# A change to a kernel

A Trainium2 kernel in raw Bass. Each change is traced through the code before it is run; then its result is given, and at the end why.

## The inputs

From the reference program:

~~~python
kernel_name = 'mk_decoder_postln_d1_seqx_r8_c02a98'
~~~

The reference program's inputs, by name, type and shape:

~~~text
x: float32 [16, 128, 256]
ctx_2048: float32 [16, 128, 256]
mask_SxS2_bc0: bool [128, 128]
mask_BxS2_bk0: bool [16, 128]
L0_attn_wq_a: float32 [256, 192]
L0_attn_q_a_ln_w: float32 [192]
L0_attn_wq_b: float32 [192, 3072]
L0_attn_wkv_a: float32 [256, 128]
L0_attn_kv_a_ln_w: float32 [64]
L0_attn_wkv_b: float32 [64, 4096]
L0_attn_wo: float32 [2048, 256]
L0_xattn_Wq: float32 [256, 256]
L0_xattn_bq: float32 [256]
L0_xattn_Wk: float32 [64, 256]
L0_xattn_bk: float32 [64]
L0_xattn_Wv: float32 [64, 256]
L0_xattn_bv: float32 [64]
L0_xattn_Wo: float32 [256, 256]
L0_xattn_bo: float32 [256]
L0_ffn_w_router: float32 [256, 8]
L0_ffn_w_fc: float32 [8, 256, 256]
L0_ffn_w_proj: float32 [8, 256, 256]
~~~

## The kernel

This version passes the check below. Parts that the changes do not touch are left out, as marked.

~~~python
from contextlib import ExitStack
import numpy as np
import concourse.bass as bass
from concourse import mybir
F32 = mybir.dt.float32
F32R = mybir.dt.float32r
BF16 = mybir.dt.bfloat16
U8 = mybir.dt.uint8
U32 = mybir.dt.uint32
ALU = mybir.AluOpType
ACT = mybir.ActivationFunctionType
AX = mybir.AxisListType
B, S, D = 16, 128, 256
KT_D = D // 128
H, QL, KL, DR, DN, DV = 16, 192, 64, 64, 128, 128
QB = QL - 128
HC = 4
NCA = H // HC
XH, G, HD = 32, 8, 8
NCX = XH // HC
HALF = G // 2
SLOT = HALF * HD
E, TOPK = 8, 2
TC = 4
NCH = B // TC
NPX = 4
BIG = 1e30
MLA_SCALE = float((DN + DR) ** -0.5)
XAT_SCALE = float(HD ** -0.5)
RMS_EPS, LN_EPS = 1e-6, 1e-5
def decoder_layer(nc, io):
    with ExitStack() as ctx:
        def sb(name, shape, dt=F32):
            return ctx.enter_context(nc.sbuf_tensor(name, shape, dt))
        def ps(name):
            return ctx.enter_context(nc.psum_tensor(name, [128, 512], F32))
        def sem(name):
            return ctx.enter_context(nc.semaphore(name))
        def f32(t):
            return t.bitcast(F32)
        x2_hbm = nc.dram_tensor("x2_hbm", (B, S, D), F32).ap()
# ... lines 42 to 54 left out
        with nc.sbuf_tensor("stage1", [128, 4096], F32) as stage1:
# ... lines 56 to 62 left out
        with nc.sbuf_tensor("WQh", [128, 2, H, 128], F32R) as WQh:
# ... lines 64 to 68 left out
        VO = sb("VO", [128, H // 2, D])
# ... lines 70 to 96 left out
        KT = sb("KT", [128, 128])
# ... lines 98 to 100 left out
        QT = sb("QT", [128, HC * 128])
# ... lines 102 to 122 left out
        QX = sb("QX", [128, NCX, 128], F32R)
        KX = sb("KX", [128, 2, HALF, 128], F32R)
# ... lines 125 to 141 left out
        def loaded(name, shape, dt=F32):
            return setup_only.enter_context(nc.sbuf_tensor(name, shape, dt))
# ... lines 144 to 195 left out
        a_aT = sem("a_aT")
# ... lines 197 to 203 left out
        p_s = sem("p_s")
# ... lines 205 to 266 left out
        def there(i):
            return not isinstance(i, int) or 0 <= i < B
        def have(eng, s, i, per, k):
            if there(i):
                eng.wait_ge(s, i * per + k)
        def freed(eng, s, i, per, k):
            have(eng, s, i - 1, per, k)
        def mla_chunk(j, c):
            return j + c // NCA, c % NCA
        def xat_chunk(x, c):
            return x + c // NCX, c % NCX
        def pipeline(eng, step):
            for j in range(-1, LOOP_FROM):
                step(j)
            with eng.Fori(LOOP_FROM, B - 2) as j:
                step(j)
            for j in range(B - 2, B + 3):
                step(j)
        def phase_b_begins(j, n):
            return isinstance(j, int) and (j, n) == (B, 0)
        def early_expert(j, n):
            e = (j - B) * NCA + n - 1 if isinstance(j, int) else -1
            return [e] if 0 <= e < E else []
        def first(c):
            return isinstance(c, int) and c == 0
        def final(c):
            return isinstance(c, int) and c == NCH - 1
        def prepare_at(c):
            return E - 1 if first(c) else E - 3
        def route_at(c):
            return E - 1 if first(c) else E - 2
        def chunks(eng, expert):
            with eng.Fori(1, NCH - 1) as c:
                for e in range(E):
                    expert(c, e)
            for e in range(E):
                expert(NCH - 1, e)
        def earlier(eng, s, c, per, k):
            if not first(c) or k > 0:
                eng.wait_ge(s, c * per + k)
        LOOP_FROM = 4
        N_CONST, N_LO = 12, 4
        F_V, F_LN, F_AC = 13, 3 * TC, TC * E
        n_setup = 18
        SETUP = 16 * n_setup
# ... lines 312 to 314 left out
            def bc(ap, n):
                return ap.partition_broadcast(128)
# ... lines 317 to 330 left out
            def load_xT(i):
                freed(sp, a_xs, i, 2, 2)
                sp.dma_start(xT[:], io["xT"][:, :, bass.ds(i * S, S)]).then_inc(d_x, 16)
            def load_x_res(i):
                freed(sp, v_l1, i, 3, 1)
                sp.dma_start(x_res[:], io["x"][i]).then_inc(d_xr, 16)
            def load_ctx(i):
                freed(sp, b_xs, i, 2, 1)
                freed(sp, w_xs, i, 2, 1)
                sp.dma_start(ctxT[:], io["ctxT"][:, :, bass.ds(i * S, S)]).then_inc(d_c, 16)
            def load_pad(i):
                freed(sp, w_cm, i, 1, 1)
                sp.dma_start(pad8[:], io["padmask"][i].partition_broadcast(128)).then_inc(d_p, 16)
            def store_x2(i):
                have(sp, w_x2, i, 1, 1)
                sp.dma_start(x2_hbm[i], x2[:]).then_inc(d_x2, 16)
            def step(j):
                if phase_b_begins(j, 0): load_chunk(0)
                if isinstance(j, int) and j == B + 1: load_chunk(1)
                if there(j + 2): load_xT(j + 2)
                if there(j): load_x_res(j)
                if there(j - 3): store_x2(j - 3)
                if there(j): load_ctx(j)
                if there(j): load_pad(j)
                if isinstance(j, int) and j == -1:
                    sp.wait_ge(s_p, 2 * NCA)
                    sp.dma_start(wfc, io["wfc"]).then_inc(wf_ld, 16)
                    sp.dma_start(wpj, io["wpj"]).then_inc(wf_ld, 16)
            def load_chunk(c):
                if not first(c):
                    sp.wait_ge(f_ac, c * F_AC + (TC - F_AC))
                sp.wait_ge(d_x2, 16 * min(B, TC * (c + 1)) if isinstance(c, int) else 16 * B)
                sp.dma_start(x2c[:], x2_hbm[bass.ds(c * TC, TC)].rearrange("t p d -> p t d")).then_inc(f_ld, 16)
            def store_chunk(c):
                sp.wait_ge(f_ln, c * F_LN + F_LN)
                sp.dma_start(io["out"][bass.ds(c * TC, TC)].rearrange("t p d -> p t d"), y3[:]).then_inc(f_st, 16)
# ... lines 367 to 375 left out
        def _(pe):
# ... lines 377 to 398 left out
            def split_matmul(out, terms):
                for k, (w, m) in enumerate(terms):
                    last = pe.matmul(out, w, m, start=(k == 0), stop=(k == len(terms) - 1))
                return last
# ... lines 403 to 409 left out
            def mla_latents_T(i):
                have(pe, g_qk, i, 3, 3)
                have(pe, v_qk, i, 5, 5)
                freed(pe, v_qT, i, NCA, NCA)
                pe.transpose(qb[:, 0:128], qn[:, 0:128], ident[:])
                pe.transpose(qb[:, 128:256], qn[:, 128:256], ident[:])
                pe.transpose(qb[:, 256:384], kvn[:], ident[:]).then_inc(p_aT, 1)
            def mla_query(i, n):
                if n == 0:
                    have(pe, a_aT, i, 3, 3)
                    have(pe, v_aT, i, 1, 1)
                else:
                    have(pe, v_qT, i, NCA, n)
                hs = slice(HC * n, HC * n + HC)
                split_matmul(qb[:], [(qAh[:], WQh[:, 0, hs, :]), (qAh[:], WQl[:, 0, hs, :]), (qAl[:], WQh[:, 0, hs, :]),
                                     (qBs[:], WQh[:, 1, hs, :]), (qBs[:], WQl[:, 1, hs, :])]).then_inc(p_q, 1)
            def mla_query_T(i, n):
                have(pe, g_rp, i, 2 * NCA, 2 * n + 2)
                for j in range(HC):
                    last = pe.transpose(qb[:, j * 128:(j + 1) * 128], Qs[:, j, :], ident[:])
                last.then_inc(p_qT, 1)
            def mla_scores(i, n):
                have(pe, v_qT, i, NCA, n + 1)
                if n >= 2:
                    have(pe, a_pT, i, NCA, n - 1)
                else:
                    freed(pe, a_pT, i, NCA, n + 3)
                bank = sa[n % 2]
                for j in range(HC):
                    last = pe.matmul(bank[:, j * 128:(j + 1) * 128], QT[:, j * 128:(j + 1) * 128], KT[:],
                                     start=True, stop=True)
                last.then_inc(p_s, 1)
            def mla_probs_T(i, n):
                have(pe, a_ex, i, NCA, n + 1)
                for j in range(HC):
                    last = pe.transpose(sa[n % 2][:, j * 128:(j + 1) * 128], Pa[:, n % 2, j * 128:(j + 1) * 128], ident[:])
                last.then_inc(p_pT, 1)
            def mla_values(i, n):
                have(pe, a_pT, i, NCA, n + 1)
                if n == 0:
                    have(pe, g_kv, i, 1, 1)
                    freed(pe, v_l1, i, 3, 1)
                elif n == 1:
                    have(pe, a_oT, i, NCA, n)
                    have(pe, v_qk, i + 1, 5, 5)
                else:
                    have(pe, a_oT, i, NCA, n)
                for j in range(HC):
                    last = pe.matmul(ob[:, j * 65:(j + 1) * 65], PTa[:, n % 2, j * 128:(j + 1) * 128], kv[:],
                                     start=True, stop=True)
                last.then_inc(p_pv, 1)
            def mla_out_T(i, n):
                have(pe, v_o, i, NCA, n + 1)
                for k in range(2):
                    last = pe.transpose(ob[:, k * 128:(k + 1) * 128],
                                        Oa[:, 2 * k:2 * k + 2, :].rearrange("p h c -> p (h c)"), ident[:])
                last.then_inc(p_oT, 1)
            def mla_project(i):
                have(pe, a_oT, i, NCA, NCA)
                split_matmul(ob[:, 0:D], [(OTa[:, k, :], VO[:, k, :]) for k in range(H // 2)]).then_inc(p_y, 1)
            def xat_x_T(i):
                have(pe, v_x1, i, 1, 1)
                have(pe, w_l2, i - 2, 3, 1)
                for k in range(KT_D):
                    last = pe.transpose(mb[:, k * 128:(k + 1) * 128], x1[:, k * 128:(k + 1) * 128], ident[:])
                last.then_inc(q_xT, 1)
            def xat_qkv(i):
# ... lines 477 to 484 left out
                last.then_inc(q_qkv, 1)
            def xat_keys_T(i):
                have(pe, b_ar, i, 2, 2)
                have(pe, g_ar, i, 2, 1)
                for k in range(2):
                    last = pe.transpose(mb[:, k * 128:(k + 1) * 128],
                                        karr[:, k].rearrange("p a b c -> p (a b c)"), ident[:])
                last.then_inc(q_kT, 1)
            def xat_queries_T(i, half):
                have(pe, g_ar, i, 2, 2)
                if half == 0:
                    have(pe, w_kx, i, 2, 2)
                else:
                    have(pe, b_qx, i, 2, 1)
                for r in range(HC):
                    last = pe.transpose(mb[:, r * 128:(r + 1) * 128],
                                        qarr[:, half * HC + r].rearrange("p a b -> p (a b)"), ident[:])
                last.then_inc(q_qx, 1)
            def xat_scores(i, n):
                if n == 0:
                    have(pe, w_kx, i, 2, 2)
                    freed(pe, w_ms, i, NCX, NCX)
                else:
                    have(pe, w_ms, i, NCX, n)
                if n % HC == 0:
                    have(pe, b_qx, i, 2, n // HC + 1)
                pe.matmul(sx[0][:], QX[:, n, :], KX[:, n // HC].rearrange("p g s -> p (g s)"), start=True, stop=True)\
                  .then_inc(q_s, 1)
            def xat_probs_T(i, n):
                have(pe, b_ex, i, NCX, n + 1)
                if n == 0:
                    freed(pe, b_pT, i, NCX, NCX)
                else:
                    have(pe, b_pT, i, NCX, n)
                for j in range(HC):
                    last = pe.transpose(sx[1][:, j * 128:(j + 1) * 128], Px[:, n % NPX, j * 128:(j + 1) * 128], ident[:])
                last.then_inc(q_pT, 1)
            def xat_values(i, n):
                have(pe, b_pT, i, NCX, n + 1)
                if n == 0:
                    have(pe, g_vx, i, 1, 1)
                    freed(pe, w_o, i, 3, 3)
                for j in range(HC):
                    c = (n * HC + j) * (HD + 1)
                    last = pe.matmul(xo[:, c:c + HD + 1], PTx[:, n % 2, j * 128:(j + 1) * 128],
                                     vx[:, (n // HC) * HALF + j, :], start=True, stop=True)
                last.then_inc(q_pv, 1)
            def xat_out_T(i):
                have(pe, w_o, i, 3, 3)
                have(pe, b_qx, i + 1, 2, 2)
                for k in range(KT_D):
                    last = pe.transpose(mb[:, k * 128:(k + 1) * 128],
                                        Ox[:, k * 16:(k + 1) * 16, :].rearrange("p h c -> p (h c)"), ident[:])
                last.then_inc(q_oT, 1)
            def xat_project(i):
                have(pe, b_oT, i, 1, 1)
                have(pe, w_oT, i, 1, 1)
                terms = []
                for k in range(KT_D):
                    terms += [(OTxh[:, k, :], xwh[:, k, 384:640]), (OTxh[:, k, :], xwl[:, k, 384:640]),
                              (OTxl[:, k, :], xwh[:, k, 384:640])]
                split_matmul(mb[:, 0:D], terms).then_inc(q_y, 1)
            def piece(x, c):
                if c + 3 != NCX and there(xat_chunk(x, c + 3)[0]): xat_scores(*xat_chunk(x, c + 3))
                if there(xat_chunk(x, c + 1)[0]): xat_probs_T(*xat_chunk(x, c + 1))
                if there(x): xat_values(x, c)
            def step(j):
                for n in range(NCA):
                    if phase_b_begins(j, n): prepare_T(0)
                    if n == NCA - 1 and there(j - 1): xat_scores(j - 1, 0)
                    if there(mla_chunk(j, n + 1)[0]): mla_scores(*mla_chunk(j, n + 1))
                    if n == 0 and there(j - 1): mla_project(j - 1)
                    if n == 2 and there(j + 1): mla_latents_T(j + 1)
                    piece(j - 2, 2 * n)
                    if n == 0 and there(j - 3): xat_out_T(j - 3)
                    if n == 1 and there(j - 1): xat_x_T(j - 1)
                    if n == 3 and there(j - 1): xat_queries_T(j - 1, 1)
                    if there(mla_chunk(j, n + 2)[0]): mla_query(*mla_chunk(j, n + 2))
                    if n == 2 and there(j - 1): xat_keys_T(j - 1)
                    if there(j): mla_values(j, n)
                    piece(j - 2, 2 * n + 1)
                    if n == 0 and there(j - 3): xat_project(j - 3)
                    if n == 1 and there(j - 1): xat_qkv(j - 1)
                    if there(j): mla_out_T(j, n)
                    if there(mla_chunk(j, n + 2)[0]): mla_query_T(*mla_chunk(j, n + 2))
                    if there(mla_chunk(j, n + 1)[0]): mla_probs_T(*mla_chunk(j, n + 1))
                    if n == 0 and there(j + 1): mla_latents(j + 1)
                    if n == 2 and there(j - 1): xat_queries_T(j - 1, 0)
                    if phase_b_begins(j, n): route(0)
                    for e in early_expert(j, n): expert(0, e)
            def prepare_T(c):
                pe.wait_ge(f_ld, c * 16 + 16)
                if isinstance(c, int) and c == 0:
                    pe.wait_ge(a_pT, B * NCA)
                    pe.wait_ge(wf_ok, 2)
                elif isinstance(c, int) and c == 1:
                    pe.wait_ge(b_pT, B * NCX)
                for k in range(KT_D):
                    bank = (sa if isinstance(c, int) and c == 0 else sx)[k]
                    for t in range(TC):
                        last = pe.transpose(bank[:, t * 128:(t + 1) * 128], x2c[:, t, k * 128:(k + 1) * 128], ident[:])
                    last.then_inc(f_T, 1)
            def route(c):
                pe.wait_ge(f_ev, c * KT_D + KT_D)
                if isinstance(c, int) and c == 0:
                    pe.wait_ge(v_qT, B * NCA)
                elif isinstance(c, int) and c == 1:
                    pe.wait_ge(w_l2, B * 3)
                bank = qb if isinstance(c, int) and c == 0 else mb
                for t in range(TC):
                    last = split_matmul(bank[:, t * E:(t + 1) * E],
                                        [(x2T[:, k, t * 128:(t + 1) * 128], wr[:, k, :]) for k in range(KT_D)])
                last.then_inc(f_lg, 1)
            def hidden(c, e):
                if e == 0:
                    pe.wait_ge(f_lo, c * KT_D + KT_D)
                for m in range(2):
                    earlier(pe, f_r, c, 2 * E, 2 * (e - 1) + m + 1)
                    terms = []
                    for k in range(KT_D):
                        w = slice(m * 128, (m + 1) * 128)
                        terms += [(wfch[:, k, e, w], x2Th[:, k, :]), (wfcl[:, k, e, w], x2Th[:, k, :]),
                                  (wfch[:, k, e, w], x2Tl[:, k, :])]
                    split_matmul(sa[m][:], terms).then_inc(f_h, 1)
            def project(c, e):
                if isinstance(c, int) and (c, e) == (0, 0):
                    pe.wait_ge(f_v, 1)
                    pe.wait_ge(v_l1, B * 3)
                pe.wait_ge(f_sq, c * (2 * E) + (2 * e + 2))
                for q in range(2):
                    earlier(pe, f_ac, c, F_AC, (e - 1) * TC + 2 * q + 2)
                    for u in range(2):
                        t = 2 * q + u
                        last = split_matmul((qb, ob)[q][:, u * D:(u + 1) * D],
                                            [(h2[:, e % 2, k, t * 128:(t + 1) * 128], wpj[:, e, k, :]) for k in range(KT_D)])
                    last.then_inc(f_y, 1)
            def expert(c, e):
                if e == 0:
                    if not first(c): project(c - 1, E - 1)
                    hidden(c, 0)
                else:
                    hidden(c, e)
# ... lines 627 to 633 left out
        def _(act):
# ... lines 635 to 650 left out
            def mla_split(i):
                have(act, d_x, i, 16, 16)
                freed(act, p_a, i, 1, 1)
                act.activation(xTh[:], xT[:], ACT.Copy).then_inc(a_xs, 1)
            def mla_squares(i):
                have(act, p_a, i, 1, 1)
                freed(act, g_rs, i, 2, 2)
                act.activation(sqj[:], ob[:, 0:QL], ACT.Square, scale=float(QL ** -0.5), accum_out=ms[:, 0:1]).then_inc(a_sq, 1)
                act.wait_ge(a_sq, i * 2 + 1)
                act.activation(sqj[:, 0:KL], ob[:, QL:QL + KL], ACT.Square, scale=float(KL ** -0.5),
                               accum_out=ms[:, 1:2]).then_inc(a_sq, 1)
            def mla_latents_take(i):
                have(act, p_aT, i, 1, 1)
                act.activation(qAh[:], qb[:, 0:128], ACT.Copy).then_inc(a_aT, 1)
                act.activation(qBs[:], qb[:, 128:256], ACT.Copy).then_inc(a_aT, 1)
                act.activation(KT[:], qb[:, 256:384], ACT.Copy).then_inc(a_aT, 1)
            def mla_query_take(i, n):
                have(act, p_q, i, NCA, n + 1)
                act.activation(Qs[:].rearrange("p h c -> p (h c)"), qb[:], ACT.Copy).then_inc(a_q, 1)
            def mla_exp(i, n):
                have(act, g_sub, i, NCA, n + 1)
                act.activation(Pa[:, n % 2, :], Pa[:, n % 2, :], ACT.Exp, scale=MLA_SCALE).then_inc(a_ex, 1)
            def mla_probs_take(i, n):
                have(act, p_pT, i, NCA, n + 1)
                if n >= 2:
                    have(act, p_pv, i, NCA, n - 1)
                else:
                    freed(act, p_pv, i, NCA, n + 3)
                act.activation(PTa[:, n % 2, :], sa[n % 2][:], ACT.Copy).then_inc(a_pT, 1)
            def mla_out_take(i, n):
                have(act, p_oT, i, NCA, n + 1)
                act.activation(OTa[:, 2 * n:2 * n + 2, :].rearrange("p k t -> p (k t)"), ob[:, 0:256], ACT.Copy)\
                   .then_inc(a_oT, 1)
            def xat_split_ctx(i):
                have(act, d_c, i, 16, 16)
                freed(act, q_qkv, i, 1, 1)
                act.activation(xch[:, 2:4, :], ctxT[:], ACT.Copy).then_inc(b_xs, 1)
            def xat_split_x(i):
                have(act, q_xT, i, 1, 1)
                act.activation(xch[:, 0:2, :].rearrange("p k t -> p (k t)"), mb[:, 0:256], ACT.Copy).then_inc(b_xs, 1)
            def xat_arrange_hi(i):
                have(act, w_qkv, i, 1, 1)
                freed(act, q_qx, i, 2, 2)
                act.activation(qarr[:, :, 0:2, :].bitcast(F32R),
                               qkv[:, 0:256].rearrange("p (n c) -> p n c", n=NCX).unsqueeze(2).to_broadcast([128, NCX, 2, SLOT]),
                               ACT.Copy).then_inc(b_ar, 1)
                act.activation(karr[:, :, :, 0, :].bitcast(F32R),
                               qkv[:, 256:320].rearrange("p (n c) -> p n c", n=2).unsqueeze(2).to_broadcast([128, 2, 2, SLOT]),
                               ACT.Copy).then_inc(b_ar, 1)
            def xat_queries_take(i, half):
                have(act, q_qx, i, 2, half + 1)
                freed(act, q_s, i, NCX, (half + 1) * HC)
                act.activation(QX[:, half * HC:(half + 1) * HC, :].rearrange("p n t -> p (n t)"), mb[:], ACT.Copy)\
                   .then_inc(b_qx, 1)
            def xat_exp(i, n):
                have(act, h_sub, i, NCX, n + 1)
                act.activation(Px[:, n % NPX, :], Px[:, n % NPX, :], ACT.Exp, scale=XAT_SCALE).then_inc(b_ex, 1)
            def xat_probs_take(i, n):
                have(act, q_pT, i, NCX, n + 1)
                if n >= 2:
                    have(act, q_pv, i, NCX, n - 1)
                else:
                    freed(act, q_pv, i, NCX, n + NCX - 1)
                act.activation(PTx[:, n % 2, :], sx[1][:], ACT.Copy).then_inc(b_pT, 1)
            def xat_out_take(i):
                have(act, q_oT, i, 1, 1)
                act.activation(OTxh[:].rearrange("p k t -> p (k t)"), mb[:, 0:256], ACT.Copy).then_inc(b_oT, 1)
            def step(j):
                for n in range(NCA):
                    if phase_b_begins(j, n): prepare_T(0)
                    if n == 2 and there(j + 1): mla_latents_take(j + 1)
                    if there(xat_chunk(j - 2, 2 * n + 1)[0]): xat_probs_take(*xat_chunk(j - 2, 2 * n + 1))
                    if there(xat_chunk(j - 2, 2 * n + 2)[0]): xat_exp(*xat_chunk(j - 2, 2 * n + 2))
                    if n == 0 and there(j - 3): xat_out_take(j - 3)
                    if n == 1 and there(j - 1): xat_split_x(j - 1)
                    if n == 3 and there(j - 1): xat_queries_take(j - 1, 1)
                    if there(mla_chunk(j, n + 2)[0]): mla_query_take(*mla_chunk(j, n + 2))
                    if there(mla_chunk(j, n + 1)[0]): mla_exp(*mla_chunk(j, n + 1))
                    if there(xat_chunk(j - 2, 2 * n + 2)[0]): xat_probs_take(*xat_chunk(j - 2, 2 * n + 2))
                    if there(xat_chunk(j - 2, 2 * n + 3)[0]): xat_exp(*xat_chunk(j - 2, 2 * n + 3))
                    if there(j): mla_out_take(j, n)
                    if n == 1 and there(j - 1): xat_arrange_hi(j - 1)
                    if there(mla_chunk(j, n + 1)[0]): mla_probs_take(*mla_chunk(j, n + 1))
                    if n == 0 and there(j + 1): mla_squares(j + 1)
                    if n == 2 and there(j - 1): xat_queries_take(j - 1, 0)
                    if n == 3 and there(j): xat_split_ctx(j)
                    if n == 3 and there(j + 2): mla_split(j + 2)
                    if phase_b_begins(j, n): route(0)
                    for e in early_expert(j, n): expert(0, e)
            def prepare_T(c):
                for k in range(KT_D):
                    act.wait_ge(f_T, c * KT_D + (k + 1))
                    if k == 0 and not first(c):
                        act.wait_ge(f_lo, c * KT_D)
                    bank = (sa if isinstance(c, int) and c == 0 else sx)[k]
                    act.activation(x2T[:, k, :], bank[:], ACT.Copy).then_inc(f_ev, 1)
            def route(c):
                act.wait_ge(f_v, c * F_V + 3)
                act.activation(p2e[:], dd[:], ACT.Exp).then_inc(f_p2, 1)
            def split(c):
                act.wait_ge(f_ev, c * KT_D + KT_D)
                if not first(c):
                    act.wait_ge(f_h, c * (2 * E))
                for k in range(KT_D):
                    act.activation(x2Th[:, k, :], x2T[:, k, :], ACT.Copy).then_inc(f_hi, 1)
            def expert(c, e):
                if e == 0: split(c)
                for m in range(2):
                    act.wait_ge(f_h, c * (2 * E) + (2 * e + m + 1))
                    earlier(act, f_sq, c, 2 * E, 2 * (e - 1) + m + 1)
                    act.activation(hr[:, m, :], sa[m][:], ACT.Relu).then_inc(f_r, 1)
                if e == prepare_at(c) and not final(c): prepare_T(c + 1)
                if e == E - 1 and not final(c): route(c + 1)
            mla_split(0)
            pipeline(act, step)
            chunks(act, expert)
        @block.vector
        def _(dve):
            dve.memset(mhalf[:], -0.5).then_inc(c_ok, 1)
            dve.memset(zero[:], 0.0).then_inc(c_ok, 1)
            dve.memset(rms_eps[:], RMS_EPS).then_inc(c_ok, 1)
            dve.memset(ln_eps[:], LN_EPS).then_inc(c_ok, 1)
            dve.memset(kv[:, KL:KL + 1], 1.0).then_inc(c_ok, 1)
            dve.memset(vx[:, :, HD:HD + 1], 1.0).then_inc(c_ok, 1)
            dve.wait_ge(d_ld, SETUP)
            dve.tensor_tensor(stage3[:, 0:2048].rearrange("p (h c) -> p h c", c=KL),
                              stage3[:, 0:2048].rearrange("p (h c) -> p h c", c=KL),
                              kvln[:].unsqueeze(1).to_broadcast([128, 2 * H, KL]), ALU.mult).then_inc(c_ok, 1)
            dve.wait_ge(c_ok, N_CONST)
            dve.tensor_tensor(wal[:], wa[:], f32(wah[:]), ALU.subtract).then_inc(c_lo, 1)
            dve.tensor_tensor(xwl[:], xw[:], f32(xwh[:]), ALU.subtract).then_inc(c_lo, 1)
            for k in range(2):
                dve.scalar_tensor_tensor(WQl[:, k, :, 0:DR], wpe[:, k], qln[:, k:k + 1], f32(WQh[:, k, :, 0:DR]),
                                         ALU.mult, ALU.subtract).then_inc(c_lo, 1)
            for n in range(NCA):
                hs = slice(HC * n, HC * n + HC)
                for k in range(2):
# ... lines 788 to 792 left out
            def mla_split(i):
                have(dve, a_xs, i, 2, 1)
                dve.tensor_tensor(xTl[:], xT[:], f32(xTh[:]), ALU.subtract).then_inc(a_xs, 1)
            def mla_normalise(i):
                have(dve, g_rs, i, 2, 2)
                freed(dve, p_aT, i, 1, 1)
                freed(dve, g_qk, i, 3, 3)
                freed(dve, g_kv, i, 1, 1)
                dve.tensor_scalar(qraw[:], ob[:, 128:QL], rstd[:, 0:1], None, ALU.mult).then_inc(v_qk, 1)
                dve.tensor_tensor(kc[:], ob[:, 256:320], cosine[:], ALU.mult).then_inc(v_qk, 1)
                dve.tensor_tensor(ks[:].rearrange("p (a c) -> p a c", a=2),
                                  ob[:, 256:320].rearrange("p (a c) -> p a c", a=2)[:, ::-1, :],
                                  sine[:].rearrange("p (a c) -> p a c", a=2), ALU.mult).then_inc(v_qk, 1)
                dve.tensor_scalar(qn[:, 0:128], ob[:, 0:128], rstd[:, 0:1], None, ALU.mult).then_inc(v_qk, 1)
                dve.tensor_scalar(kvn[:, 64:128], ob[:, QL:QL + KL], rstd[:, 1:2], None, ALU.mult).then_inc(v_qk, 1)
            def mla_latents_lo(i):
                have(dve, a_aT, i, 3, 3)
                dve.tensor_tensor(qAl[:], qb[:, 0:128], f32(qAh[:]), ALU.subtract).then_inc(v_aT, 1)
            def mla_rotate_sine(i, n):
                have(dve, a_q, i, NCA, n + 1)
                if n > 0:
                    have(dve, g_rp, i, 2 * NCA, 2 * n)
                else:
                    freed(dve, g_rp, i, 2 * NCA, 2 * NCA)
                dve.tensor_tensor(rsin[:].rearrange("p h (a c) -> p h a c", a=2),
                                  Qs[:, :, 0:DR].rearrange("p h (a c) -> p h a c", a=2)[:, :, ::-1, :],
                                  sine[:].rearrange("p (a c) -> p a c", a=2).unsqueeze(1).to_broadcast([128, HC, 2, DR // 2]),
                                  ALU.mult).then_inc(v_rp, 1)
            def mla_query_T_take(i, n):
# ... lines 822 to 826 left out
                dve.tensor_copy(QT[:], qb[:]).then_inc(v_qT, 1)
            def mla_max(i, n):
                have(dve, p_s, i, NCA, n + 1)
                masked = Pa[:, n % 2, :].rearrange("p (h s) -> p h s", h=HC)
                dve.tensor_tensor(masked, sa[n % 2][:].rearrange("p (h s) -> p h s", h=HC),
                                  causal[:].unsqueeze(1).to_broadcast([128, HC, 128]), ALU.add).then_inc(v_ms, 1)
                if n > 0:
                    have(dve, g_sub, i, NCA, n)
                else:
                    freed(dve, g_sub, i, NCA, NCA)
                have(dve, v_ms, i, NCA, n + 1)
                dve.tensor_reduce(mxa[:], masked, AX.X, ALU.max).then_inc(v_mx, 1)
            def mla_out_norm(i, n):
                have(dve, p_pv, i, NCA, n + 1)
                if n > 0:
                    have(dve, v_o, i, NCA, n)
                else:
                    freed(dve, v_o, i, NCA, NCA)
                o = ob[:, 0:HC * 65].rearrange("p (h c) -> p h c", h=HC)
                dve.reciprocal(rec[:].unsqueeze(2), o[:, :, KL:KL + 1]).then_inc(v_rc, 1)
                have(dve, v_rc, i, NCA, n + 1)
                dve.tensor_tensor(Oa[:], o[:, :, 0:KL], rec[:].unsqueeze(2).to_broadcast([128, HC, KL]), ALU.mult)\
                   .then_inc(v_o, 1)
            def mla_norm_stats(i):
                have(dve, p_y, i, 1, 1)
                have(dve, d_xr, i, 16, 16)
                freed(dve, v_x1, i, 1, 1)
                dve.tensor_tensor(r1[:], x_res[:], ob[:, 0:D], ALU.add).then_inc(v_l1, 1)
                have(dve, v_l1, i, 3, 1)
                dve.bn_stats(st1[:], r1[:]).then_inc(v_l1, 1)
                have(dve, v_l1, i, 3, 2)
                freed(dve, g_l1, i, 2, 2)
                dve.tensor_copy(carry[:], st1[:, 0:1])
                dve.bn_aggr(mv1[:], st1[:]).then_inc(v_l1, 1)
            def mla_norm(i):
                have(dve, g_l1, i, 2, 2)
                freed(dve, q_xT, i, 1, 1)
                freed(dve, g_x1, i, 1, 1)
                dve.tensor_scalar(x1[:], r1[:], mv1[:, 0:1], rs1[:], ALU.subtract, ALU.mult).then_inc(v_x1, 1)
            def xat_split_ctx(i):
                have(dve, b_xs, i, 2, 1)
                dve.tensor_tensor(xcl[:, 2:4, :], ctxT[:], f32(xch[:, 2:4, :]), ALU.subtract).then_inc(w_xs, 1)
            def xat_split_x(i):
                have(dve, b_xs, i, 2, 2)
                dve.tensor_tensor(xcl[:, 0:2, :].rearrange("p k t -> p (k t)"), mb[:, 0:256],
                                  f32(xch[:, 0:2, :].rearrange("p k t -> p (k t)")), ALU.subtract).then_inc(w_xs, 1)
            def xat_bias(i):
                have(dve, q_qkv, i, 1, 1)
                freed(dve, b_ar, i, 2, 2)
                freed(dve, g_ar, i, 2, 2)
                freed(dve, g_vx, i, 1, 1)
                dve.tensor_tensor(qkv[:], mb[:, 0:384], bqkv[:], ALU.add).then_inc(w_qkv, 1)
            def xat_mask(i):
                have(dve, d_p, i, 16, 16)
                freed(dve, q_s, i, NCX, NCX)
                dve.scalar_tensor_tensor(comb[:], pad8[:], -BIG, ssmask[:], ALU.mult, ALU.add).then_inc(w_cm, 1)
            def xat_keys(i, half):
                have(dve, q_kT, i, 1, 1)
                freed(dve, q_s, i, NCX, (half + 1) * HC)
                dve.tensor_tensor(KX[:, half], mb[:, half * 128:(half + 1) * 128].unsqueeze(1).to_broadcast([128, HALF, 128]),
                                  groupsel[:].unsqueeze(2).to_broadcast([128, HALF, 128]), ALU.mult).then_inc(w_kx, 1)
            def xat_max(i, n):
                have(dve, q_s, i, NCX, n + 1)
                if n == 0:
                    have(dve, w_cm, i, 1, 1)
                if n == NCX - 1:
                    freed(dve, w_o, i, 3, 1)
                masked = Px[:, n % NPX, :].rearrange("p (h s) -> p h s", h=HC)
                dve.tensor_tensor(masked, sx[0][:].rearrange("p (h s) -> p h s", h=HC),
                                  comb[:].unsqueeze(1).to_broadcast([128, HC, 128]), ALU.add).then_inc(w_ms, 1)
                have(dve, w_ms, i, NCX, n + 1)
                dve.tensor_reduce(mxx[:, n, :], masked, AX.X, ALU.max).then_inc(w_mx, 1)
            def xat_out_norm(i):
                have(dve, q_pv, i, NCX, NCX)
                o = xo[:, 0:XH * (HD + 1)].rearrange("p (h c) -> p h c", h=XH)
                dve.scalar_tensor_tensor(den[:].unsqueeze(2), mxx[:, NCX - 1, 0:1].unsqueeze(1).to_broadcast([128, XH, 1]), -BIG / 2,
                                         o[:, :, HD:HD + 1], ALU.is_gt, ALU.mult).then_inc(w_o, 1)
                have(dve, w_o, i, 3, 1)
                dve.reciprocal(recx[:], den[:]).then_inc(w_o, 1)
                have(dve, w_o, i, 3, 2)
                freed(dve, q_oT, i, 1, 1)
                dve.tensor_tensor(Ox[:], o[:, :, 0:HD], recx[:].unsqueeze(2).to_broadcast([128, XH, HD]), ALU.mult)\
                   .then_inc(w_o, 1)
            def xat_out_lo(i):
                have(dve, b_oT, i, 1, 1)
                dve.tensor_tensor(OTxl[:].rearrange("p k t -> p (k t)"), mb[:, 0:256],
                                  f32(OTxh[:].rearrange("p k t -> p (k t)")), ALU.subtract).then_inc(w_oT, 1)
            def xat_norm_stats(i):
                have(dve, q_y, i, 1, 1)
                have(dve, g_xb, i, 1, 1)
                freed(dve, w_x2, i, 1, 1)
                dve.tensor_tensor(r2[:], x1b[:], mb[:, 0:D], ALU.add).then_inc(w_l2, 1)
                have(dve, w_l2, i, 3, 1)
                dve.bn_stats(st2[:], r2[:]).then_inc(w_l2, 1)
                have(dve, w_l2, i, 3, 2)
                freed(dve, g_l2, i, 2, 2)
                dve.tensor_copy(carry[:], st2[:, 0:1])
                dve.bn_aggr(mv2[:], st2[:]).then_inc(w_l2, 1)
            def xat_norm(i):
                have(dve, g_l2, i, 2, 2)
                freed(dve, d_x2, i, 16, 16)
                dve.tensor_scalar(x2[:], r2[:], mv2[:, 0:1], rs2[:], ALU.subtract, ALU.mult).then_inc(w_x2, 1)
            def step(j):
                for n in range(NCA):
                    if n == NCA - 1 and there(j - 1): xat_max(j - 1, 0)
                    if there(mla_chunk(j, n + 1)[0]): mla_max(*mla_chunk(j, n + 1))
                    if n == 0 and there(j - 1): mla_norm_stats(j - 1)
                    if n == 1 and there(j + 1): mla_normalise(j + 1)
                    if n == 1 and there(j - 3): xat_norm(j - 3)
                    if n == 2 and there(j + 1): mla_latents_lo(j + 1)
                    if there(xat_chunk(j - 2, 2 * n + 3)[0]): xat_max(*xat_chunk(j - 2, 2 * n + 3))
                    if n == 0 and there(j - 1): mla_norm(j - 1)
                    if n == 0 and there(j - 3): xat_out_lo(j - 3)
                    if n == 1 and there(j - 1): xat_split_x(j - 1)
                    if there(mla_chunk(j, n + 2)[0]): mla_rotate_sine(*mla_chunk(j, n + 2))
                    if n == 2 and there(j - 1):
                        xat_keys(j - 1, 0)
                        xat_keys(j - 1, 1)
                    if there(j): mla_out_norm(j, n)
                    if 2 * n + 4 != NCX and there(xat_chunk(j - 2, 2 * n + 4)[0]): xat_max(*xat_chunk(j - 2, 2 * n + 4))
                    if n == 0 and there(j - 3): xat_norm_stats(j - 3)
                    if n == 1 and there(j - 1): xat_bias(j - 1)
                    if n == 2 and there(j - 1):
                        xat_mask(j - 1)
                    if n == 3 and there(j - 2): xat_out_norm(j - 2)
                    if there(mla_chunk(j, n + 2)[0]): mla_query_T_take(*mla_chunk(j, n + 2))
                    if n == 3 and there(j): xat_split_ctx(j)
                    if n == 3 and there(j + 2): mla_split(j + 2)
                    if phase_b_begins(j, n):
                        route(0)
                        route_weights(0)
                    for e in early_expert(j, n): expert(0, e)
            def after(c, k):
                dve.wait_ge(f_v, c * F_V + k)
            def split(c):
                for k in range(KT_D):
                    dve.wait_ge(f_hi, c * KT_D + (k + 1))
                    dve.tensor_tensor(x2Tl[:, k, :], x2T[:, k, :], f32(x2Th[:, k, :]), ALU.subtract).then_inc(f_lo, 1)
            def route(c):
                dve.wait_ge(f_lg, c + 1)
                bank = qb if isinstance(c, int) and c == 0 else mb
                dve.tensor_copy(lg[:].rearrange("p t e -> p (t e)"), bank[:, 0:TC * E]).then_inc(f_v, 1)
                after(c, 1)
                dve.tensor_copy(carry[:], lg[:, 0, 0:1])
                for t in range(TC):
                    last = dve.max(top[:, t, :], lg[:, t, :])
                last.then_inc(f_v, 1)
                after(c, 2)
                dve.tensor_tensor(dd[:].unsqueeze(2), top[:, :, 1:2], top[:, :, 0:1], ALU.subtract).then_inc(f_v, 1)
                for t in range(TC):
                    last = dve.max_index(topi[:, t, :], top[:, t, :], lg[:, t, :])
                last.then_inc(f_v, 1)
            def route_weights(c):
                after(c, 4)
                dve.tensor_copy(topf[:], topi[:, :, 0:2]).then_inc(f_v, 1)
                dve.wait_ge(f_p2, c + 1)
                dve.tensor_scalar(p2d[:], p2e[:], 1.0, None, ALU.add).then_inc(f_v, 1)
                after(c, 6)
                dve.reciprocal(pr[:, :, 0:1].rearrange("p t a -> p (t a)"), p2d[:]).then_inc(f_v, 1)
                after(c, 7)
                dve.tensor_tensor(pr[:, :, 1:2].rearrange("p t a -> p (t a)"), p2e[:],
                                  pr[:, :, 0:1].rearrange("p t a -> p (t a)"), ALU.mult).then_inc(f_v, 1)
                after(c, 8)
                for oh, a in ((oh1, 0), (oh2, 1)):
                    dve.tensor_tensor(oh[:], eidx[:].unsqueeze(1).to_broadcast([128, TC, E]),
                                      topf[:, :, a:a + 1].to_broadcast([128, TC, E]), ALU.is_equal).then_inc(f_v, 1)
                after(c, 10)
                for oh, a in ((oh1, 0), (oh2, 1)):
                    dve.tensor_tensor(oh[:], oh[:], pr[:, :, a:a + 1].to_broadcast([128, TC, E]), ALU.mult).then_inc(f_v, 1)
            def route_sum(c):
                after(c, 12)
                dve.tensor_tensor(wt[:], oh1[:], oh2[:], ALU.add).then_inc(f_v, 1)
                after(c, 13)
            def accumulate(c, e):
                for t in range(TC):
                    if t % 2 == 0:
                        dve.wait_ge(f_y, c * (2 * E) + (2 * e + t // 2 + 1))
                    if e > 0:
                        dve.wait_ge(f_ac, c * F_AC + ((e - 1) * TC + t + 1))
                    dve.scalar_tensor_tensor(acc[:, t, :], (qb, ob)[t // 2][:, (t % 2) * D:(t % 2 + 1) * D],
                                             wt[:, t, e:e + 1], (x2c if e == 0 else acc)[:, t, :], ALU.mult, ALU.add)\
                       .then_inc(f_ac, 1)
# ... lines 1009 to 1043 left out
        def _(gp):
            gp.wait_ge(c_ok, N_CONST)
            def power(dst, var, tmp, eps, s, i, per=2):
                gp.tensor_tensor(tmp, var, eps.to_broadcast(list(tmp.shape)), ALU.add).then_inc(s, 1)
                gp.wait_ge(s, i * per + 1)
                gp.tensor_tensor(dst, tmp, mhalf[:, 0:1].to_broadcast(list(tmp.shape)), ALU.pow).then_inc(s, 1)
            def mla_rstd(i):
                have(gp, a_sq, i, 2, 2)
                freed(gp, v_qk, i, 5, 5)
                power(rstd[:], ms[:], mse[:], rms_eps[:], g_rs, i)
            def mla_rest(i):
                have(gp, v_qk, i, 5, 3)
                freed(gp, p_aT, i, 1, 1)
                gp.tensor_tensor(kvn[:, 0:64], kc[:], ks[:], ALU.add).then_inc(g_qk, 1)
                gp.tensor_copy(qn[:, 128:192].bitcast(F32R), qraw[:]).then_inc(g_qk, 1)
                have(gp, g_qk, i, 3, 2)
                gp.tensor_tensor(qn[:, 192:256], qraw[:], qn[:, 128:192], ALU.subtract).then_inc(g_qk, 1)
            def mla_keep_values(i):
                have(gp, v_qk, i, 5, 5)
                freed(gp, p_pv, i, NCA, NCA)
                gp.tensor_tensor(kv[:, 0:KL], kvn[:, 64:128], zero[:].to_broadcast([128, KL]), ALU.add).then_inc(g_kv, 1)
            def mla_rotate(i, n):
                have(gp, a_q, i, NCA, n + 1)
                gp.tensor_tensor(rcos[:], Qs[:, :, 0:DR], cosine[:].unsqueeze(1).to_broadcast([128, HC, DR]), ALU.mult)\
                  .then_inc(g_rp, 1)
                have(gp, g_rp, i, 2 * NCA, 2 * n + 1)
                have(gp, v_rp, i, NCA, n + 1)
                gp.tensor_tensor(Qs[:, :, 0:DR], rcos[:], rsin[:], ALU.add).then_inc(g_rp, 1)
            def mla_less_max(i, n):
                have(gp, v_mx, i, NCA, n + 1)
                scores = Pa[:, n % 2, :].rearrange("p (h s) -> p h s", h=HC)
                gp.tensor_tensor(scores, scores, mxa[:].unsqueeze(2).to_broadcast([128, HC, 128]), ALU.subtract)\
                  .then_inc(g_sub, 1)
            def xat_less_max(i, n):
                have(gp, w_mx, i, NCX, n + 1)
                scores = Px[:, n % NPX, :].rearrange("p (h s) -> p h s", h=HC)
                gp.tensor_tensor(scores, scores, mxx[:, n, :].unsqueeze(2).to_broadcast([128, HC, 128]), ALU.subtract)\
                  .then_inc(h_sub, 1)
            def mla_norm(i):
                have(gp, v_l1, i, 3, 3)
                freed(gp, v_x1, i, 1, 1)
                power(rs1[:], mv1[:, 1:2], ve1[:], ln_eps[:], g_l1, i)
            def xat_keep(i):
                have(gp, v_x1, i, 1, 1)
                freed(gp, g_xb, i, 1, 1)
                gp.tensor_tensor(x1k[:], x1[:], zero[:].to_broadcast([128, D]), ALU.add).then_inc(g_x1, 1)
            def xat_keep_biased(i):
                have(gp, g_x1, i, 1, 1)
                freed(gp, w_l2, i, 3, 1)
                gp.tensor_tensor(x1b[:], x1k[:], bo[:], ALU.add).then_inc(g_xb, 1)
            def xat_arrange_lo(i):
                have(gp, b_ar, i, 2, 2)
                gp.tensor_tensor(karr[:, :, :, 1, :],
                                 qkv[:, 256:320].rearrange("p (n c) -> p n c", n=2).unsqueeze(2).to_broadcast([128, 2, 2, SLOT]),
                                 karr[:, :, :, 0, :], ALU.subtract).then_inc(g_ar, 1)
                gp.tensor_tensor(qarr[:, :, 2:4, :],
                                 qkv[:, 0:256].rearrange("p (n c) -> p n c", n=NCX).unsqueeze(2).to_broadcast([128, NCX, 2, SLOT]),
                                 qarr[:, :, 0:2, :], ALU.subtract).then_inc(g_ar, 1)
            def xat_keep_values(i):
                have(gp, w_qkv, i, 1, 1)
                freed(gp, q_pv, i, NCX, NCX)
                gp.tensor_tensor(vx[:, :, 0:HD], qkv[:, 320:384].rearrange("p (g d) -> p g d", g=G),
                                 zero[:].unsqueeze(2).to_broadcast([128, G, HD]), ALU.add).then_inc(g_vx, 1)
            def xat_norm(i):
                have(gp, w_l2, i, 3, 3)
                freed(gp, w_x2, i, 1, 1)
                power(rs2[:], mv2[:, 1:2], ve2[:], ln_eps[:], g_l2, i)
            def step(j):
                for n in range(NCA):
                    if n == NCA - 1 and there(j - 1): xat_less_max(j - 1, 0)
                    if there(mla_chunk(j, n + 1)[0]): mla_less_max(*mla_chunk(j, n + 1))
                    if n == 0 and there(j - 1): mla_norm(j - 1)
                    if n == 1 and there(j + 1): mla_rest(j + 1)
                    if there(xat_chunk(j - 2, 2 * n + 3)[0]): xat_less_max(*xat_chunk(j - 2, 2 * n + 3))
                    if there(mla_chunk(j, n + 2)[0]): mla_rotate(*mla_chunk(j, n + 2))
                    if 2 * n + 4 != NCX and there(xat_chunk(j - 2, 2 * n + 4)[0]):
                        xat_less_max(*xat_chunk(j - 2, 2 * n + 4))
                    if n == 0 and there(j - 3): xat_norm(j - 3)
                    if n == 0 and there(j + 1): mla_rstd(j + 1)
                    if n == 1 and there(j - 1): xat_arrange_lo(j - 1)
                    if n == 2 and there(j - 2): xat_keep_biased(j - 2)
                    if n == 2 and there(j - 1): xat_keep(j - 1)
                    if n == 3 and there(j - 1): xat_keep_values(j - 1)
                    if n == 3 and there(j + 1): mla_keep_values(j + 1)
                    for e in early_expert(j, n): expert(0, e)
                if isinstance(j, int) and j == 0:
                    gp.wait_ge(wf_ld, 32)
                    gp.tensor_copy(wfch[:], wfc).then_inc(wf_ok, 1)
                    gp.wait_ge(wf_ok, 1)
                    gp.tensor_tensor(wfcl[:], wfc, f32(wfch[:]), ALU.subtract).then_inc(wf_ok, 1)
            def norm(c):
                gp.wait_ge(f_ln, c * F_LN + 2 * TC)
                power(rs3[:], mv3[:, :, 1:2].rearrange("p t a -> p (t a)"), ve3[:], ln_eps[:], f_gl, c)
            def expert(c, e):
                for m in range(2):
                    gp.wait_ge(f_r, c * (2 * E) + (2 * e + m + 1))
                    earlier(gp, f_y, c, 2 * E, 2 * (e - 1))
                    gp.tensor_tensor(h2[:, e % 2, m, :], hr[:, m, :], hr[:, m, :], ALU.mult).then_inc(f_sq, 1)
                if e == 0 and not first(c): norm(c - 1)
            pipeline(gp, step)
            chunks(gp, expert)
            norm(NCH - 1)
def kernel(**inputs):
    import concourse.bacc as bacc
    from concourse.bass_utils import run_bass_kernel_spmd
    a = {k: np.asarray(v) for k, v in inputs.items()}
    x, ctx = a["x"], a["ctx_2048"]
    wq_b = a["L0_attn_wq_b"].reshape(QL, H, DN + DR)
    wkv_b = a["L0_attn_wkv_b"].reshape(KL, H, DN + DV)
    rest = slice(128, QL)
    nopeT = wq_b[:, :, :DN].transpose(2, 1, 0)
    qln = a["L0_attn_q_a_ln_w"]
    def group_order(w, axis):
        w = np.moveaxis(w, axis, -1)
        lead = w.shape[:-1]
        w = w.reshape(*lead, 2, HALF, HC, HD).swapaxes(-3, -2).reshape(*lead, XH * HD)
        return np.moveaxis(w, -1, axis)
    def tokens_last(v):
        return v.reshape(B * S, KT_D, 128).transpose(2, 1, 0)
    inv = 1.0 / np.float32(10000.0) ** (np.arange(0, DR, 2, dtype=np.float32) / np.float32(DR))
    angle = np.outer(np.arange(S, dtype=np.float32), inv.astype(np.float32)).astype(np.float32)
    cos, sin = np.cos(angle), np.sin(angle)
    row = np.arange(128)
    arrays = {
        "x": x, "xT": tokens_last(x), "ctxT": tokens_last(ctx),
        "ssmask": a["mask_SxS2_bc0"], "padmask": a["mask_BxS2_bk0"],
        "wa": np.concatenate([a["L0_attn_wq_a"], a["L0_attn_wkv_a"]], axis=1),
        "wqnT": np.concatenate([nopeT, nopeT[:, :, rest]], axis=2),
        "wkvT": np.stack([wkv_b[:, :, :DN].transpose(2, 1, 0), wkv_b[:, :, DN:].transpose(2, 1, 0)], axis=1),
        "wpe": np.stack([wq_b[:128, :, DN:], np.concatenate([wq_b[rest, :, DN:]] * 2)], axis=1),
        "wo": a["L0_attn_wo"],
        "qln": np.stack([qln[:128], np.concatenate([qln[rest]] * 2)], axis=1),
        "kvln": a["L0_attn_kv_a_ln_w"],
        "xw": np.concatenate([group_order(a["L0_xattn_Wq"], 0).T, a["L0_xattn_Wk"].T, a["L0_xattn_Wv"].T,
                              group_order(a["L0_xattn_Wo"], 1).T], axis=1),
        "bqkv": np.concatenate([group_order(a["L0_xattn_bq"], 0), a["L0_xattn_bk"], a["L0_xattn_bv"]]),
        "bo": a["L0_xattn_bo"],
        "wr": a["L0_ffn_w_router"],
# ... lines 1182 to 1187 left out
        "c_eidx": np.tile(np.arange(E, dtype=np.float32), (128, 1)),
# ... lines 1189 to 1191 left out
    io = {k: nc.dram_tensor(f"in_{k}", v.shape, mybir.dt.from_np(v.dtype), kind="ExternalInput").ap()
          for k, v in arrays.items()}
    io["out"] = nc.dram_tensor("out_x", (B, S, D), F32, kind="ExternalOutput").ap()
# ... lines 1195 to 1198 left out
~~~

## The check

Each version is built for the chip and then run in the instruction-level simulator with its race detector on. The run must end, and the outputs must be finite and agree with the reference within bounds. A version can fail by a data race, a semaphore race, a deadlock, NaN or inf, wrong values, a read of memory that it has not written, or a refusal by the build. The simulator fills memory that was never written with NaN and refuses most reads of bytes that still belong to an earlier tile. The race detector takes semaphore waits and drains, with what follows from them, as order. Queue order serves between TensorE's matmuls and transposes, except in the row-tile case below; on another engine it does not order a compute instruction's write after an earlier compute instruction's read, whatever the distance. It also counts as data races, when nothing orders them, two engines on one PSUM bank and 32-partition quadrant, reads included; two matmuls from different row tiles of one tiling mode into one bank and quadrant; and two Pool instructions in which different Q7 cores both read or both write the same 16 partitions, the cores being counted from each operand's start partition. A wait on an engine's compute instruction covers its earlier compute instructions. Most reads of SBUF or PSUM bytes last written under another tensor's name are refused, padding included.

## Change 1, to the kernel above

~~~diff
--- before.py
+++ after.py
@@ -552,10 +552,10 @@
                 for n in range(NCA):
                     if phase_b_begins(j, n): prepare_T(0)
                     if n == NCA - 1 and there(j - 1): xat_scores(j - 1, 0)
-                    if there(mla_chunk(j, n + 1)[0]): mla_scores(*mla_chunk(j, n + 1))
                     if n == 0 and there(j - 1): mla_project(j - 1)
                     if n == 2 and there(j + 1): mla_latents_T(j + 1)
                     piece(j - 2, 2 * n)
+                    if there(mla_chunk(j, n + 1)[0]): mla_scores(*mla_chunk(j, n + 1))
                     if n == 0 and there(j - 3): xat_out_T(j - 3)
                     if n == 1 and there(j - 1): xat_x_T(j - 1)
                     if n == 3 and there(j - 1): xat_queries_T(j - 1, 1)
@@ -929,20 +929,21 @@
             def step(j):
                 for n in range(NCA):
                     if n == NCA - 1 and there(j - 1): xat_max(j - 1, 0)
-                    if there(mla_chunk(j, n + 1)[0]): mla_max(*mla_chunk(j, n + 1))
                     if n == 0 and there(j - 1): mla_norm_stats(j - 1)
                     if n == 1 and there(j + 1): mla_normalise(j + 1)
                     if n == 1 and there(j - 3): xat_norm(j - 3)
                     if n == 2 and there(j + 1): mla_latents_lo(j + 1)
                     if there(xat_chunk(j - 2, 2 * n + 3)[0]): xat_max(*xat_chunk(j - 2, 2 * n + 3))
+                    if there(mla_chunk(j, n + 1)[0]): mla_max(*mla_chunk(j, n + 1))
                     if n == 0 and there(j - 1): mla_norm(j - 1)
                     if n == 0 and there(j - 3): xat_out_lo(j - 3)
                     if n == 1 and there(j - 1): xat_split_x(j - 1)
                     if there(mla_chunk(j, n + 2)[0]): mla_rotate_sine(*mla_chunk(j, n + 2))
                     if n == 2 and there(j - 1):
                         xat_keys(j - 1, 0)
+                    if there(j): mla_out_norm(j, n)
+                    if n == 2 and there(j - 1):
                         xat_keys(j - 1, 1)
-                    if there(j): mla_out_norm(j, n)
                     if 2 * n + 4 != NCX and there(xat_chunk(j - 2, 2 * n + 4)[0]): xat_max(*xat_chunk(j - 2, 2 * n + 4))
                     if n == 0 and there(j - 3): xat_norm_stats(j - 3)
                     if n == 1 and there(j - 1): xat_bias(j - 1)
@@ -1111,10 +1112,10 @@
             def step(j):
                 for n in range(NCA):
                     if n == NCA - 1 and there(j - 1): xat_less_max(j - 1, 0)
-                    if there(mla_chunk(j, n + 1)[0]): mla_less_max(*mla_chunk(j, n + 1))
                     if n == 0 and there(j - 1): mla_norm(j - 1)
                     if n == 1 and there(j + 1): mla_rest(j + 1)
                     if there(xat_chunk(j - 2, 2 * n + 3)[0]): xat_less_max(*xat_chunk(j - 2, 2 * n + 3))
+                    if there(mla_chunk(j, n + 1)[0]): mla_less_max(*mla_chunk(j, n + 1))
                     if there(mla_chunk(j, n + 2)[0]): mla_rotate(*mla_chunk(j, n + 2))
                     if 2 * n + 4 != NCX and there(xat_chunk(j - 2, 2 * n + 4)[0]):
                         xat_less_max(*xat_chunk(j - 2, 2 * n + 4))
~~~

### Trace

1. The hunks.
- PE `step`: `mla_scores(n+1)` moves below `mla_project(j-1)`, `mla_latents_T(j+1)` and `piece(j-2, 2n)`. It reads QT and KT, writes `sa`, and increments `p_s`.
- DVE `step`, first move: `mla_max(n+1)` goes below norm stats, `mla_normalise`, `xat_norm`, `mla_latents_lo` and `xat_max(2n+3)`. It touches `sa`, Pa, mxa, `v_ms` and `v_mx`.
- DVE `step`, second move: `mla_out_norm(j,n)` goes between `xat_keys` half 0 and half 1. It touches `ob`, rec and Oa against `mb`, KX and `w_kx`.
- Pool `step`: `mla_less_max(n+1)` goes below `mla_norm`, `mla_rest` and `xat_less_max(2n+3)`. It touches Pa and `g_sub`.

2. Does the new PE order deadlock against DVE? At n, `piece(j-2, 2n)` issues `xat_scores(2n+3)`, which needs `w_ms` from `xat_max(2n+2)`. DVE issues that one at n-1, through `2 * n + 4`. It then issues `xat_probs_T(2n+1)`, which needs `b_ex` from `xat_exp(2n+1)`, issued by ACT at n-1, and `xat_values(2n)`, which needs `b_pT` from the take of 2n at n-1. None of these needs `mla_scores(n+1)`. DVE's `xat_max(2n+3)` needs `q_s` from that piece, now ahead of scores on PE and ahead of `mla_max` on DVE. At n=2, `c + 3` is 7; at n=3 it is 9, so chunk 1 of j-1, after chunk 0 at the top of n=3. The orders agree.

3. Do the other waits ahead of `mla_max` close a cycle? At n=0 `mla_norm_stats(j-1)` needs `p_y`; `mla_project` waits for `a_oT` from j-1's last take and now precedes scores. At n=1 `mla_normalise` needs `g_rs`, and `xat_norm` needs `g_l2`; Pool issues both at n=0. At n=2 `mla_latents_lo` needs `a_aT`, then `p_aT`, then PE's `mla_latents_T(j+1)`, which needs `g_qk`, `v_qk` and `v_qT` of j at 4, the last from `mla_query_T_take(j,3)` at n=1. No cycle appears in the printed lines; the waits at the top of `mla_query_T_take` are left out.

4. Pool: `mla_norm` waits for `v_l1` at 3 and `mla_rest` for `v_qk` at 3. DVE issues both before `mla_max` of the same n. `mla_less_max` still waits for `v_mx` itself, and `mla_max` still waits for the previous `g_sub` before rewriting mxa. Pa and mxa keep their guards.

5. `xat_keys` split: half 1 reads `mb`, and `xat_queries_T(j-1,0)`, the next writer of `mb`, waits for `w_kx` at 2. `mla_out_norm(j,2)` waits for `p_pv` from `mla_values(j,2)`, which PE issues after `xat_keys_T` and before those queries. That move closes on these waits.

6. Which buffers did the old scores position protect implicitly? Scores read `KT[:]` for every chunk of i. KT is written by ACT in `mla_latents_take(i)`: `act.activation(KT[:], qb[:, 256:384], ACT.Copy)`, whose only wait is `have(act, p_aT, i, 1, 1)`. There is no `freed` on `p_s`. In the old order at n=2, PE issued `mla_scores(j,3)` and then `mla_latents_T(j+1)`. Since matmuls complete in program order, the `p_aT` increment covered the last read of KT.

7. Run the new order at j=0, n=2. PE issues `mla_latents_T(1)`, raising `p_aT` to 2. `piece(-2,4)` does nothing for absent tiles. Then comes `mla_scores(0,3)`, reading KT of tile 0. ACT at the head of n=2 runs `mla_latents_take(1)` once `p_aT` is 2 and overwrites KT with tile 1's keys.

8. Does another wait order the two? Scores(0,3) waits for `v_qT` at 4 and `a_pT` at 2, both from before ACT's n=2 take. On ACT's side, the prior instructions at n=1 include `mla_exp(0,2)`, which needs scores of chunk 2 only. Nothing makes ACT wait for `p_s` at 4. For j from 2 on, `piece(j-2,4)` adds waits on `b_ex`, `b_pT` and `w_ms` from n=1 work, which does not include `a_aT` of j+1. So the KT read and KT write are unordered in both directions, for each j from 0 to 14. The boundary j=-1 is harmless, because `mla_scores(-1,3)` is absent.

9. Weighing: deadlock closes in the printed lines, and the DVE and Pool moves hold. The KT overlap is present on every schedule from j=0. It could also give wrong scores, but the unordered SBUF access between PE and ACT would be reported first. The forecast is a data race on KT.

Verdict before the run: it fails with a data race (chance of passing: 3 in 100).

### Result

The version failed with a data race.

~~~text
RaceCondition: Single-core race (core 0)
WRITE(KT) without proper synchronization with prior op READ(KT) which is PE instruction #142, but this WRITE is only synchronized with PE instructions through #138.
Prior Instruction I-418 :  PE Matmult out=[dt.float32@sa1_set+384:[[512, 128], [1, 128]]] in=[dt.float32@KT_set:[[128, 128], [1, 128]], dt.float32@QT_set+384:[[512, 128], [1, 128]]] start_tensor_calc=True stop_tensor_calc=True tile_size=(128, 128) tile_position=(0, 0)  update:S[p_s]++1
Current Instruction I-3345 : ACT Activation out=[dt.float32@KT_set:[[128, 128], [1, 128]]] in=[dt.float32@qb_set+256:[[512, 128], [1, 128]], 0, 1, 0] func=ActivationFunctionType.Copy  update:S[a_aT]++1
~~~

## Trying a fix

Steps 6 to 8 found this fault: PE #142, the matmul into `sa1_set+384`, is the last head of `mla_scores(0, 3)`, reading KT. The ACT write of KT is `mla_latents_take(1)`, ordered only through PE #138, the latent transposes. A repair must put `p_s` of chunk 3 before that write; a wait there keeps the moved scores.

~~~diff
--- before.py
+++ after.py
@@ -662,4 +662,5 @@
             def mla_latents_take(i):
                 have(act, p_aT, i, 1, 1)
+                freed(act, p_s, i, NCA, NCA)
                 act.activation(qAh[:], qb[:, 0:128], ACT.Copy).then_inc(a_aT, 1)
                 act.activation(qBs[:], qb[:, 128:256], ACT.Copy).then_inc(a_aT, 1)
~~~

Before tile i's keys replace KT, ACT waits for all four score chunks of tile i-1, so every KT read is covered; tile 0 skips the wait. The new risk is a deadlock: ACT now waits at n=2 for PE to pass `piece(j - 2, 4)` and the scores. Their printed waits rest on exponentials and takes issued at n=0 or n=1, so no cycle shows. A second race in left-out lines remains possible, but is less likely than a pass. Chance of passing: 88 in 100.

The patched version passed the check.

The run confirms that the wait on `p_s` removes the reported race and that no deadlock or second race shows; the patched version was not run on a chip. The patch cures the fault and keeps every move. It gives up ACT's freedom at n = 2 to pass `mla_scores(j, 3)`. The try's "must put `p_s`" is too strict: with `mla_latents_T` moved below `mla_scores`, the `p_aT` increment would again cover the read of KT. The forecast's "exponentials and takes" misses `w_ms` from `xat_max`, on DVE at n = 1.

## Why change 1 failed

The deciding rule is the check's: a wait on a PE compute instruction covers its earlier compute instructions, and no later one. In the first kernel `mla_scores(j, 3)` came before `mla_latents_T(j + 1)`, so the `p_aT` increment covered the read of KT. The Trainium skill's PSUM page says matmuls start and complete in program order.

A chip could be harmed too: the code leaves independent engines free to mix the next tile's keys into chunk 3's scores.

The trace in hindsight. The forecast was right. Step 6 decided it by asking what the old scores position had protected, and by finding that `mla_latents_take` waits on `p_aT` alone. Steps 7 and 8 carried it to chunk 3 with counts that hold: `p_aT` at 2, `v_qT` at 4, `a_pT` at 2, and j from 0 to 14. Step 3 rested partly on the left-out top of `mla_query_T_take` and said so. The patched version keeps the moved scores, `mla_max`, `mla_less_max` and the split `xat_keys`, with `mla_latents_lo` still ahead of `mla_max`. The doubts of steps 2 to 5 about those moves are therefore settled for the check, for all of them together and with the added wait in place. The trace named no second fault, and the run showed none.

To carry over. When a read is moved past an instruction on the same engine whose semaphore releases a later overwrite, check whether that increment was the only thing covering the read; here the overwrite of KT had no wait of its own on `p_s`.
